# A change to a kernel

A Trainium2 kernel in raw Bass. Each change is traced through the code before it is run; then its result is given, and at the end why.

## The inputs

From the reference program:

~~~python
kernel_name = 'mk_decoder_preln_d2_seqx_r8_edf5b8'
~~~

The reference program's inputs, by name, type and shape:

~~~text
x: float32 [64, 64, 128]
ctx_1024: float32 [64, 64, 128]
L0_attn_wq: float32 [128, 128]
L0_attn_bq: float32 [128]
L0_attn_wk: float32 [128, 128]
L0_attn_bk: float32 [128]
L0_attn_wv: float32 [128, 128]
L0_attn_bv: float32 [128]
L0_attn_wo: float32 [128, 128]
L0_attn_bo: float32 [128]
L0_xattn_igate_kernel: float32 [384, 4]
L0_xattn_igate_bias: float32 [4]
L0_xattn_fgate_kernel: float32 [384, 4]
L0_xattn_fgate_bias: float32 [4]
L0_xattn_outnorm_scale: float32 [128]
L0_ffn_sW1: float32 [1, 128, 512]
L0_ffn_sb1: float32 [1, 512]
L0_ffn_sW2: float32 [1, 512, 128]
L0_ffn_sb2: float32 [1, 128]
L0_ffn_rW1: float32 [15, 128, 256]
L0_ffn_rb1: float32 [15, 256]
L0_ffn_rW2: float32 [15, 256, 128]
L0_ffn_rb2: float32 [15, 128]
L0_ffn_gW: float32 [128, 15]
L0_ffn_gb: float32 [15]
L1_attn_Wq: float32 [128, 128]
L1_attn_Wk: float32 [128, 128]
L1_attn_Wv: float32 [128, 128]
L1_attn_Wo: float32 [128, 128]
L1_xattn_gamma_x: float32 [128]
L1_xattn_beta_x: float32 [128]
L1_xattn_gamma_l: float32 [128]
L1_xattn_beta_l: float32 [128]
L1_xattn_Wq: float32 [128, 512]
L1_xattn_Wkv: float32 [128, 1024]
L1_xattn_Wo: float32 [512, 128]
L1_ffn_phi: float32 [128, 64, 32]
L1_ffn_W: float32 [64, 128, 128]
L1_ffn_b: float32 [64, 128]
~~~

## The kernel

This version passes the check below. Parts that the changes do not touch are left out, as marked.

~~~python
from contextlib import ExitStack
import numpy as np
import concourse.bass as bass
from concourse import mybir
from concourse.alu_op_type import AluOpType as ALU
ACT = mybir.ActivationFunctionType
F32 = mybir.dt.float32
BF16 = mybir.dt.bfloat16
F32R = mybir.dt.float32r
AX = mybir.AxisListType.X
P = 128
B, S, D = 64, 64, 128
NT = B * S // P
# ... lines 14 to 60 left out
def load_and_norm(nc, g, io):
# ... lines 62 to 64 left out
    with Mem(nc, "ld") as m:
# ... lines 66 to 134 left out
        def _(act):
# ... lines 136 to 143 left out
            def turn(t, u):
# ... lines 145 to 151 left out
                at = bass.ds(t * P, P)
                act.activation(g["xnT"][:, at], bank[:, 0:P], ACT.Copy).then_inc(copied, 1)
                act.activation(g["ctxT"][:, at], bank[:, P:2 * P], ACT.Copy).then_inc(copied, 1)
                act.activation(g["cnT"][:, at], bank[:, 2 * P:3 * P], ACT.Identity, bias=g["gbx"][:, 1:2],
# ... lines 156 to 222 left out
def attention(nc, g, io, layer):
# ... lines 224 to 226 left out
    with Mem(nc, f"at{layer}") as m:
# ... lines 228 to 254 left out
        s_done, maxed, exped, centred, c_exped = (m.sem(n) for n in ("s_done", "maxed", "exped", "centred", "c_exped"))
        summed, inverted, probs_ready = m.sem("summed"), m.sem("inverted"), m.sem("probs_ready")
# ... lines 257 to 269 left out
        def _(pe):
# ... lines 271 to 273 left out
            def turn(t, u):
# ... lines 275 to 313 left out
                if has(k):
# ... lines 315 to 318 left out
                    for c in range(4):
                        for b in range(PER):
                            for par in range(2):
                                j = 2 * c + par
                                at = 16 * (1 - par)
                                mm = pe.matmul(p_o[32 * c:32 * c + 32, b * S:(b + 1) * S], vblk[:, v, b, j, at:at + 32],
# ... lines 325 to 332 left out
                if has(k):
                    pe.wait_ge(q_ready, k + 1)
                    pe.wait_ge(kblk_ready, k + 1)
                    for hf in range(2):
                        if has(k - 1):
                            pe.wait_ge(centred if hf else exped, k)
# ... lines 339 to 345 left out
        def _(dve):
            dve.memset(vblk[:, :, :, :, :], 0.0).then_inc(zeroed, 1)
            dve.wait_ge(consts_in, 16 * len(loads))
            def turn(t, u):
                k, v = t + 1, (u + 1) % R
                if has(k):
# ... lines 352 to 359 left out
                    dve.tensor_tensor(pr[:, v, half:].rearrange("p (h k) -> p h k", h=HH), scores[1],
                                      col_bc(small[:, v, 0, HH:NH], S), ALU.add).then_inc(centred, 1)
# ... lines 362 to 373 left out
                if has(k):
                    dve.wait_ge(c_exped, k + 1)
                    dve.tensor_reduce(small[:, v, 1, HH:NH], pr[:, v, half:].rearrange("p (h k) -> p h k", h=HH), AX, ALU.add).then_inc(summed, 1)
# ... lines 377 to 388 left out
                if has(k):
                    dve.wait_ge(summed, k + 1)
# ... lines 391 to 428 left out
        def _(act):
            act.wait_ge(consts_in, 16 * len(loads))
            act.wait_ge(zeroed, 1)
            def turn(t, u):
# ... lines 433 to 441 left out
                if has(k):
# ... lines 443 to 449 left out
                    act.wait_ge(centred, k + 1)
# ... lines 451 to 492 left out
        same, tri = m.sb("same", [P, P]), m.sb("tri", [P, P])
# ... lines 494 to 758 left out
CS, CE = FF // P, FF_R // P
# ... lines 760 to 762 left out
def experts(nc, g, io):
# ... lines 764 to 768 left out
    with Mem(nc, "ff") as m:
# ... lines 770 to 783 left out
        for lo in range(0, NE, EG):
# ... lines 785 to 787 left out
            for e in range(lo, hi):
                at = slice(CE * (e - lo), CE * (e - lo + 1))
                into = whole[:, (len(pieces) - 1) % 2]
                w_loads[-1].append((into[:, 0, at, :], io["L0_ffn_rW1"][e].rearrange("i (c f) -> i c f", c=CE)))
                w_loads[-1].append((into[:, 1, at, :], io["L0_ffn_rW2"][e].rearrange("(c f) d -> f c d", c=CE)))
# ... lines 793 to 926 left out
        def split_weights(dve, i):
            at = pieces[i]
            n = at.stop - at.start
            dve.wait_ge(w_rounded, 2 * (i + 1))
            for a, (low, high) in enumerate(((w1l, w1h), (w2l, w2h))):
                dve.tensor_tensor(low[:, at, :], whole[:, i % 2, a, 0:n, :], high[:, at, :].bitcast(F32), ALU.subtract).then_inc(w_split, 1)
# ... lines 933 to 1007 left out
        def _(act):
            act.wait_ge(consts_in, 16 * len(loads))
            act.wait_ge(zeroed, 3)
            def round_weights(i):
                at = pieces[i]
                n = at.stop - at.start
                act.wait_ge(w_in[i], 16 * len(w_loads[i]))
                for a, high in enumerate((w1h, w2h)):
                    act.activation(high[:, at, :], whole[:, i % 2, a, 0:n, :], ACT.Copy).then_inc(w_rounded, 1)
# ... lines 1017 to 1062 left out
XH, XD = 8, 64
XU = XH // 2
def cross_attention(nc, g, io):
    R = 4
    K = 2 * S
    with Mem(nc, "xa") as m:
# ... lines 1069 to 1107 left out
        def _(pe):
# ... lines 1109 to 1129 left out
            def turn(t, u):
# ... lines 1131 to 1166 left out
                if has(t):
# ... lines 1168 to 1171 left out
                    for b in range(PER):
                        for i in range(XU):
                            for h in range(2):
                                at = (2 * i + h) * XD
                                mm = pe.matmul(p_o[XD * h:XD * h + XD, i * P + b * S:i * P + (b + 1) * S], vv[:, u, b, at:at + XD],
# ... lines 1177 to 1310 left out
CW = 256
# ... lines 1312 to 1314 left out
TU = 2
UNITS = NT // TU
NU = CHUNKS * UNITS
# ... lines 1318 to 1321 left out
def soft_experts(nc, g, io, out):
    LEAD_LOGITS, LEAD_COMB, LEAD_TURN, LEAD_EXP, LEAD_NORM, LEAD_SLOTS, LEAD_Y = 36, 20, 19, 19, 3, 2, 1
# ... lines 1324 to 1331 left out
    with Mem(nc, "sm") as m:
# ... lines 1333 to 1338 left out
        top, peak, other = m.sb("top", [P, TU, CW]), m.sb("peak", [P, 2, CW]), m.sb("other", [S, CW])
# ... lines 1340 to 1353 left out
        peak_step, nmax_made, decay_made, decayed = (m.sem(n) for n in ("peak_step", "nmax_made", "decay_made", "decayed"))
        combed, turned, turn_copied = m.sem("combed"), m.sem("turned"), m.sem("turn_copied")
        centred, exped, summed, z_done, rz_made, normed = (
            m.sem(n) for n in ("centred", "exped", "summed", "z_done", "rz_made", "normed"))
# ... lines 1358 to 1363 left out
        def at(i, lead):
            j = i + lead
            return j if 0 <= j < NU else None
        def parts(j):
            return j // UNITS, j % UNITS
        steps = range(-LEAD_LOGITS, NU + 1)
        fold_before = {c * UNITS - LEAD_NORM + LEAD_LOGITS + 1: c + 1 for c in range(CHUNKS)}
# ... lines 1371 to 1374 left out
        with nc.Block() as block:
            @block.sync
            def _(sync):
                def phi_load(c):
                    sync.wait_ge(l_done, UNITS * (c - 1))
                    sync.dma_start(phi[:, c % 2, :], phi_d[c]).then_inc(phi_in[c % 2], 16)
                def w_load(c):
                    if c >= 2:
                        sync.wait_ge(y_done, 2 * UNITS * (c - 1))
                        sync.wait_ge(y_copied, 2 * UNITS * (c - 1))
# ... lines 1385 to 1401 left out
                n = UNITS // PIECES
# ... lines 1403 to 1408 left out
            def _(pe):
                for i in steps:
                    n = i + LEAD_LOGITS
                    j = at(i, LEAD_LOGITS)
                    if j is not None:
# ... lines 1414 to 1432 left out
                    j = at(i, LEAD_TURN)
                    if j is not None:
# ... lines 1435 to 1437 left out
                        for q in range(CQ):
                            for a in range(TU):
                                mm = pe.transpose(p_e[:, (q * TU + a) * P:(q * TU + a + 1) * P],
                                                  comb[:, j % 2, a, q * P:(q + 1) * P], g["ident"][:, :])
                        mm.then_inc(turned, 1)
                    j = at(i, LEAD_NORM)
                    if j is not None and j % UNITS == 0:
                        c = j // UNITS
                        if c == 0:
                            pe.wait_ge(fold_in, 16)
                        else:
                            pe.wait_ge(rz_made, c)
                        pe.wait_ge(summed, UNITS * (c + 1))
                        pe.wait_ge(l_copied, min(n, NU))
                        for a in range(TU):
                            mm = pe.matmul(p_l[(n + 1) % 2][:, 0:CW], fold[:, :], zsum[:, c % 2, a, :], start=a == 0, stop=a == TU - 1)
                        mm.then_inc(z_done, 1)
                    j = at(i, LEAD_SLOTS)
                    if j is not None:
                        c, u = parts(j)
                        if j == 0:
                            pe.wait_ge(xt_copied, NT // 4)
                        else:
                            pe.wait_ge(s_copied, 2 * j)
                        pe.wait_ge(normed, j + 1)
                        for a in range(TU):
                            for b in range(PER):
                                half = slice(b * S, (b + 1) * S)
                                mm = pe.matmul(p_s[b][:, a * CW:(a + 1) * CW], xn[half, u * TU + a, :],
                                               logits[half, j % RING_L, a, :], start=True, stop=True)
                        mm.then_inc(s_done, 1)
                    j = at(i, LEAD_Y)
                    if j is not None:
                        c, u = parts(j)
                        if u == 0:
                            pe.wait_ge(w_in[c % 2], 16 * (1 + P // SP) * (c // 2 + 1))
                        pe.wait_ge(s_copied, 2 * (j + 1))
                        for a in range(TU):
                            if j > 0:
                                pe.wait_ge(y_copied, 2 * (j - 1) + a + 1)
                            for b in range(PER):
                                for q in range(CQ):
                                    for k in range(P // SP):
                                        n_ = (P // SP) * q + k
                                        mm = pe.matmul(p_y[a][SP * k:SP * (k + 1), (b * CQ + q) * D:(b * CQ + q + 1) * D],
                                                       sT[:, j % 2, a, b, n_ * SP:(n_ + 1) * SP], w[:, c % 2, n_, :], start=True, stop=True)
                            mm.then_inc(y_done, 1)
                    j = at(i, 0)
                    if j is not None:
                        pe.wait_ge(turn_copied, j + 1)
                        if j > 0:
                            pe.wait_ge(acc_made, TU * j)
                        pe.wait_ge(y_copied, 2 * (j + 1))
                        for a in range(TU):
                            for q in range(CQ):
                                for b in range(PER):
                                    mm = pe.matmul(p_o[b * S:(b + 1) * S, a * E1:a * E1 + D + 1], combT[:, j % RING_C, q, a, b * S:(b + 1) * S],
                                                   yy[:, j % 2, a * PER + b, q, 0:D + 1], start=q == 0, stop=q == CQ - 1)
                        mm.then_inc(o_done, 1)
            @block.vector
            def _(dve):
                dve.memset(nmax[:, 0, :], -LOWEST).then_inc(set_up, 1)
                dve.memset(acc[:, :, :], 0.0).then_inc(set_up, 1)
                dve.memset(yy[:, :, :, :, D:D + 1], 1.0).then_inc(set_up, 1)
                dve.wait_ge(set_up, 3)
                for i in steps:
                    j = at(i, 0)
                    if j is not None:
                        c, u = parts(j)
                        for a in range(TU):
                            dve.wait_ge(y_done, 2 * j + a + 1)
                            if j >= 2:
                                dve.wait_ge(o_done, j - 1)
                            dve.tensor_tensor(yy[:, j % 2, a * PER:(a + 1) * PER, :, 0:D],
                                              p_y[a][:, :].rearrange("p (b q e) -> p b q e", b=PER, q=CQ),
                                              wb[:, c % 2, :, :].unsqueeze(1).to_broadcast([P, PER, CQ, D]), ALU.add).then_inc(y_copied, 1)
                    j = at(i, LEAD_NORM)
                    if j is not None and j % UNITS == 0:
                        c = j // UNITS
                        dve.wait_ge(z_done, c + 1)
# ... lines 1518 to 1523 stand in the diff
                        both = p_l[j % 2][:, :].rearrange("p (a s) -> p a s", a=TU)
                        dve.wait_ge(l_done, j + 1)
                        if u == 0 and c >= 2:
                            dve.wait_ge(nmax_made, c - 1)
# ... lines 1528 to 1534 stand in the diff
                            dve.tensor_tensor(top[:, :, :], both, top[:, :, :], ALU.max).then_inc(topped, 1)
                        if u == UNITS - 1:
                            pk = peak[:, c % 2, :]
                            dve.wait_ge(row_maxed, j + 1)
                            if c > 0:
                                dve.wait_ge(nmax_made, c)
                            dve.tensor_tensor(nmax[:, c + 1, :], nmax[:, c, :], rmax[:, c % 2, :], ALU.min).then_inc(nmax_made, 1)
                            dve.wait_ge(topped, j + 1)
                            if c >= 2:
                                dve.wait_ge(centred, UNITS * (c - 1))
# ... lines 1545 to 1556 stand in the diff
                        if j == 0:
                            dve.wait_ge(kept, 16)
                        dve.tensor_copy(combT[:, j % RING_C, :, :, :].rearrange("p q a t -> p (q a t)"), p_e[:, :]).then_inc(turn_copied, 1)
                    j = at(i, -1)
                    if j is not None:
                        c, u = parts(j)
                        dve.wait_ge(o_done, j + 1)
                        if u == 0:
                            dve.wait_ge(decayed, c + 1)
                        if c > 0:
                            dve.wait_ge(acc_made, TU * (j - UNITS + 1))
                        for a in range(TU):
                            t = u * TU + a
                            dve.scalar_tensor_tensor(acc[:, t, :], acc[:, t, :], decay[:, c, t:t + 1], p_o[:, a * E1:a * E1 + D + 1],
                                                     ALU.mult, ALU.add).then_inc(acc_made, 1)
                        if c == CHUNKS - 1:
                            tiles = slice(u * TU, (u + 1) * TU)
                            dve.wait_ge(acc_made, TU * (j + 1))
                            dve.reciprocal(total[:, tiles], acc[:, tiles, D:D + 1].rearrange("p t a -> p (t a)")).then_inc(total_made, 1)
                            if u == 0:
                                dve.wait_ge(x_in, 16)
                            dve.wait_ge(total_made, u + 1)
                            for a in range(TU):
                                t = u * TU + a
                                dve.scalar_tensor_tensor(acc[:, t, 0:D], acc[:, t, 0:D], total[:, t:t + 1], x_back[:, t, :],
                                                         ALU.mult, ALU.add).then_inc(out_made, 1)
                    j = at(i, LEAD_NORM)
                    if j is not None:
                        c, u = parts(j)
                        dve.wait_ge(rz_made, c + 1)
                        dve.wait_ge(summed, j + 1)
                        here = logits[:, j % RING_L, :, :]
                        dve.tensor_tensor(here, here, row_bc(rz[:, :], TU), ALU.mult).then_inc(normed, 1)
            @block.gpsimd
            def _(pool):
                for i in steps:
                    j = at(i, LEAD_EXP)
                    if j is not None:
                        c, u = parts(j)
                        z = zsum[:, c % 2, :, :]
                        pool.wait_ge(exped, j + 1)
                        if u == 0:
                            if c >= 2:
                                pool.wait_ge(z_done, c - 1)
                            pool.tensor_copy(z, logits[:, j % RING_L, :, :]).then_inc(summed, 1)
                        else:
                            pool.wait_ge(summed, j)
                            pool.tensor_tensor(z, z, logits[:, j % RING_L, :, :], ALU.add).then_inc(summed, 1)
                    j = at(i, LEAD_COMB)
# ... lines 1606 to 1615 stand in the diff
                    n = i + LEAD_LOGITS
                    j = at(i, LEAD_EXP)
                    if j is not None:
                        act.wait_ge(centred, j + 1)
                        here = logits[:, j % RING_L, :, :].rearrange("p a s -> p (a s)")
                        act.activation(here, here, ACT.Exp).then_inc(exped, 1)
                    j = at(i, LEAD_COMB)
                    if j is not None:
                        c, u = parts(j)
                        if u == 0:
                            act.wait_ge(nmax_made, c + 1)
                            act.wait_ge(decay_made, c + 1)
                            act.activation(decay[:, c, :], decay[:, c, :], ACT.Exp).then_inc(decayed, 1)
                        act.wait_ge(l_copied, j + 1)
                        if j >= 2:
                            act.wait_ge(turned, j - 1)
                        for a in range(TU):
                            t = u * TU + a
                            op = act.activation(comb[:, j % 2, a, :], logits[:, j % RING_L, a, :], ACT.Exp, bias=nmax[:, c + 1, t:t + 1])
                        op.then_inc(combed, 1)
                    j = at(i, LEAD_TURN)
                    if j is not None and j >= UNITS:
                        act.wait_ge(turned, j + 1)
                        if j >= RING_C:
                            act.wait_ge(o_done, j - RING_C + 1)
                        act.activation(combT[:, j % RING_C, :, :, :].rearrange("p q a t -> p (q a t)"), p_e[:, :], ACT.Copy).then_inc(turn_copied, 1)
                    if n < NT // 4:
                        act.wait_ge(xt_done, n + 1)
                        act.activation(xn[:, 4 * n:4 * n + 4, :].rearrange("p t d -> p (t d)"), (p_s + p_y)[n % 4][:, :], ACT.Copy).then_inc(xt_copied, 1)
                    j = at(i, LEAD_SLOTS)
                    if j is not None:
                        act.wait_ge(s_done, j + 1)
                        if j >= 2:
                            act.wait_ge(y_done, 2 * (j - 1))
                        for b in range(PER):
                            act.activation(sT[:, j % 2, :, b, :], p_s[b][:, :].rearrange("p (a s) -> p a s", a=TU), ACT.Copy).then_inc(s_copied, 1)
                    j = at(i, LEAD_LOGITS)
                    if j is not None:
                        act.wait_ge(topped, j + 1)
                        if j >= RING_L:
                            act.wait_ge(s_done, j - RING_L + 1)
                        act.activation(logits[:, j % RING_L, :, :].rearrange("p a s -> p (a s)"), p_l[j % 2][:, :], ACT.Copy).then_inc(l_copied, 1)
def program(nc, io, out):
    USED.clear()
    with Mem(nc, "g") as m:
        g = {}
        g["ident"] = m.sb("ident", [P, P])
        g["gbx"] = m.sb("gbx", [P, 2])
        g["gbl"] = m.sb("gbl", [P, 2])
        g["neghalf"] = m.sb("neghalf", [P, 4])
        g["eps"] = m.sb("eps", [P, 4])
        g["gate"] = m.sb("gate", [P, GATES])
        g["carries"] = 0
        g["xnT"] = m.sb("xnT", [P, NT * P])
        g["phi"] = m.sb("phi", [P, 2, CW])
        with Mem(nc, "early") as early:
            g["xs"] = early.sb("xs", [P, NT, D])
            g["ctxT"] = early.sb("ctxT", [P, NT * P])
            g["cnT"] = early.sb("cnT", [P, NT * P])
            load_and_norm(nc, g, io)
            attention(nc, g, io, 0)
            mlstm(nc, g, io)
            clear_semaphores(nc)
            experts(nc, g, io)
            attention(nc, g, io, 1)
            clear_semaphores(nc)
            cross_attention(nc, g, io)
        soft_experts(nc, g, io, out)
def shape_constants():
    p = np.arange(P)
    k = np.arange(S)
    later = k[None, :] > (p % S)[:, None]
    c = {"c_ident": np.eye(P)}
    c["c_heads"] = (p // HD)[:, None] == np.arange(NH)[None, :]
    c["c_causal"] = np.where(later, -1e9, 0.0)
    slopes = (2.0 ** (-8.0 * np.arange(1, NH + 1) / NH)).astype(np.float32)
    alike = (p // S)[:, None] == (p // S)[None, :]
    c["c_same"] = alike
    c["c_tri"] = alike & (p[:, None] <= p[None, :])
    c["c_diag"] = (p % S)[:, None] == k[None, :]
# ... lines 1696 to 1764 left out
~~~

## The check

Each version is built for the chip and then run in the instruction-level simulator with its race detector on. The run must end, and the outputs must be finite and agree with the reference within bounds. A version can fail by a data race, a semaphore race, a deadlock, NaN or inf, wrong values, a read of memory that it has not written, or a refusal by the build. The simulator fills memory that was never written with NaN and refuses most reads of bytes that still belong to an earlier tile. The race detector takes semaphore waits and drains, with what follows from them, as order. Queue order serves between TensorE's matmuls and transposes, except in the row-tile case below; on another engine it does not order a compute instruction's write after an earlier compute instruction's read, whatever the distance. It also counts as data races, when nothing orders them, two engines on one PSUM bank and 32-partition quadrant, reads included; two matmuls from different row tiles of one tiling mode into one bank and quadrant; and two Pool instructions in which different Q7 cores both read or both write the same 16 partitions, the cores being counted from each operand's start partition. A wait on an engine's compute instruction covers its earlier compute instructions. Most reads of SBUF or PSUM bytes last written under another tensor's name are refused, padding included.

## Change 1, to the kernel above

~~~diff
--- before.py
+++ after.py
@@ -1518,6 +1518,12 @@
                         if c > 0:
                             dve.wait_ge(normed, UNITS * c)
                         dve.reciprocal(rz[:, :], p_l[(i + LEAD_LOGITS + 1) % 2][:, 0:CW]).then_inc(rz_made, 1)
+                    j = at(i, LEAD_COMB)
+                    if j is not None and j % UNITS == 0:
+                        c = j // UNITS
+                        pk = peak[:, c % 2, :]
+                        dve.wait_ge(peak_step, 4 * c + 2)
+                        dve.tensor_tensor(pk[0:S, :], pk[0:S, :], other[:, :], ALU.max).then_inc(peak_step, 1)
                     j = at(i, LEAD_LOGITS)
                     if j is not None:
                         c, u = parts(j)
@@ -1528,7 +1534,7 @@
                         dve.tensor_reduce(rmax[:, c % 2, u * TU:(u + 1) * TU], both, AX, ALU.max, negate=True).then_inc(row_maxed, 1)
                         if u == 0:
                             if c > 0:
-                                dve.wait_ge(peak_step, 4 * c)
+                                dve.wait_ge(peak_step, 4 * c - 3)
                             dve.tensor_copy(top[:, :, :], both).then_inc(topped, 1)
                         else:
                             dve.wait_ge(topped, j)
@@ -1545,12 +1551,6 @@
                             dve.tensor_tensor(pk, top[:, 0, :], top[:, 1, :], ALU.max).then_inc(peak_step, 1)
                             dve.wait_ge(nmax_made, c + 1)
                             dve.tensor_tensor(decay[:, c, :], nmax[:, c + 1, :], nmax[:, c, :], ALU.subtract).then_inc(decay_made, 1)
-                            dve.wait_ge(peak_step, 4 * c + 1)
-                            dve.tensor_copy(other[:, :], pk[S:P, :]).then_inc(peak_step, 1)
-                            dve.wait_ge(peak_step, 4 * c + 2)
-                            dve.tensor_tensor(pk[0:S, :], pk[0:S, :], other[:, :], ALU.max).then_inc(peak_step, 1)
-                            dve.wait_ge(peak_step, 4 * c + 3)
-                            dve.tensor_copy(pk[S:P, :], pk[0:S, :]).then_inc(peak_step, 1)
                     j = at(i, LEAD_TURN)
                     if j is not None and j < UNITS:
                         dve.wait_ge(turned, j + 1)
@@ -1606,10 +1606,24 @@
                     if j is not None:
                         c, u = parts(j)
                         if u == 0:
+                            pk = peak[:, c % 2, :]
+                            pool.wait_ge(peak_step, 4 * c + 3)
+                            if c > 0:
+                                pool.wait_ge(summed, UNITS * c)
+                            pool.tensor_copy(pk[S:P, :], pk[0:S, :]).then_inc(peak_step, 1)
                             pool.wait_ge(peak_step, 4 * (c + 1))
                         pool.wait_ge(combed, j + 1)
                         here = logits[:, j % RING_L, :, :]
                         pool.tensor_tensor(here, here, row_bc(peak[:, c % 2, :], TU), ALU.subtract).then_inc(centred, 1)
+                    j = at(i, LEAD_LOGITS)
+                    if j is not None and j % UNITS == UNITS - 1:
+                        c = j // UNITS
+                        pk = peak[:, c % 2, :]
+                        pool.wait_ge(peak_step, 4 * c + 1)
+                        if c > 0:
+                            pool.wait_ge(centred, UNITS * c)
+                        pool.tensor_copy(other[:, :], pk[S:P, :]).then_inc(peak_step, 1)
+                        pool.wait_ge(peak_step, 4 * c + 2)
             @block.scalar
             def _(act):
                 for i in steps:
~~~

### Trace

1. The hunks in order.
- DVE gets a block at LEAD_COMB for units with `j % UNITS == 0`: wait `peak_step` 4c+2, then max of `pk[0:S]` with `other`, adding to `peak_step`.
- The DVE wait before the unit-0 overwrite of `top` goes from 4c to 4c-3.
- Three DVE ops (copy to `other`, max, copy back to `pk[S:P]`) and their waits leave the u = 15 block.
- Pool at LEAD_COMB, u = 0, gets waits on `peak_step` 4c+3 and on `summed`, then the copy `pk[S:P] <- pk[0:S]`.
- Pool gets a block at LEAD_LOGITS, u = 15: waits on 4c+1 and on `centred`, the copy `other <- pk[S:P]`, and a wait on 4c+2.

2. Schedule. NT = 32, TU = 2, so UNITS = 16. Unit 15 of chunk c meets LEAD_LOGITS at i = 16c+15-36 = 16c-21. Unit 0 meets LEAD_COMB at i = 16c-20. For c = 0 these are -21 and -20, for c = 1 they are -5 and -4, and for c = 3 they are 27 and 28. The last chunk also has both, since its j stays below NU. The steps start at -36, so no block is skipped.

3. Counts on `peak_step`. For chunk c, DVE `tensor_tensor(pk, top...)` makes 4c+1. Pool waits 4c+1 and makes 4c+2. DVE waits 4c+2 and makes 4c+3. Pool waits 4c+3 and makes 4c+4, then waits `4 * (c + 1)`. Inside a chunk each increment follows a wait on the one before. For c = 0 the values are 1, 2, 3, 4; for c = 1 they are 5, 6, 7, 8.

4. Across chunks: can DVE's increment to 4c+1 overtake Pool's increment to 4c, now that the wait on 4c is gone? Pool makes 4c at step 16(c-1)-20 = 16c-36, and DVE adds its next at step 16c-21. The direct wait there is only `centred >= UNITS * (c - 1)`, which covers chunk c-2 and is not enough alone.
For c >= 2, i = 16c-21 is at least 11. DVE opens that step with `wait_ge(y_done, 2 * j + a + 1)`, j = i. That product comes from PE step i-1, after `wait_ge(s_copied, 2 * (j + 1))`. The matching ACT copies are in ACT step i-2, behind `act.wait_ge(centred, j + 1)` with value i+18 = 16c-3. This is at least 16(c-1)+1, so Pool has issued a subtraction of chunk c-1, behind its own wait on `peak_step` 4c. The order holds.

5. The same for c = 1, DVE step -5. The y path has not started. In step -6 DVE waited `turned` 14. PE's transpose of j = 13 reads `comb`, which ACT writes at step -7 after its `centred` wait of 13, well past the first subtraction of chunk 0. The PE wait tying `turned` to `combed` sits among left-out lines (1435 to 1437); the PE wait on `l_copied` before rewriting `p_l` is left out too, at lines 1417 to 1418. Either one carries the order; the unchanged transpose must be ordered after `comb` in any case. The diff removes neither.

6. `top`. The unit-0 copy overwrites what the pk maximum of chunk c-1 read. That maximum is increment 4(c-1)+1 = 4c-3, exactly the new wait. Unit 0 of chunk c comes at i = 16c-36, the step in which DVE's new COMB block for chunk c-1 has just waited for 4(c-1)+2 = 4c-2. The wait is already met by ordered increments.

7. `other`. Pool writes it at 4c+2. The last reader is the DVE maximum 4(c-1)+3, on which Pool waited before its copy back. DVE reads after its wait on 4c+2. All [64, 256] values are written under that name before the read, for c = 0 as well.

8. `pk`. Pool reads `pk[S:P]` after 4c+1. DVE rewrites only partitions 0-63, after 4c+2. Pool then writes 64-127 after 4c+3, its own earlier read of them having been waited for. The subtraction reads both halves after 4(c+1). Slot c % 2 is reused by chunk c+2, whose maximum waits `centred` 16(c+1), meaning every subtraction of chunk c is done. The earlier full write at 4c+1 precedes the in-place maximum through 4c+2.

9. Q7 cores. The Trainium skill's GPSIMD reference warns that consecutive Pool instructions are no barrier between cores. The copy to `other` reads partitions 64-127 with cores 0-3, counted from its start partition, while a full-height op reads them with cores 4-7.
- Before it: at step 16c-21 the COMB subtraction is j = 16c-1, bringing `centred` to 16c, and `pool.wait_ge(centred, UNITS * c)` waits for exactly that. It covers the EXP addition earlier in the queue. For c = 0, EXP j = -2 and COMB j = -1 give nothing.
- After it: `pool.wait_ge(peak_step, 4 * c + 2)` holds the next EXP addition.

10. The copy back writes 64-127 with cores 0-3. The op before it is the EXP addition at step 16c-20, j = 16c-1, writing `zsum` over all partitions and making `summed` 16c. `pool.wait_ge(summed, UNITS * c)` waits for it. For c = 0 EXP has j = -1, so there is none. The wait on 4(c+1) separates the subtraction that follows. Does either new wait ask for a Pool increment later in its own queue? No; 16c is reached just above in both cases.

11. Deadlock. Pool at the end of step 16c-21 needs DVE's LOGITS block of that step. DVE's waits up to there ask, among others, for `y_done` of PE step 16c-22 and for `l_done` of PE's own LOGITS block, the first in its step; nothing there needs the new Pool copy.
DVE at step 16c-20 then waits for Pool's copy, which needs `combed` 16c from ACT step 16c-21. ACT needs `turned` 16c-2 (PE step 16c-22), `centred` 16c-1 (Pool step 16c-22), and in step 16c-22 `topped` 16c+15, made by DVE in that step. For c = 1, PE in step -6 needs DVE's TURN copies through step -7 only, while DVE stands at -4. ACT's SLOTS at 16c-22 needs `normed` 16c-19 through PE, made at DVE step 16c-23. Every dependency points back in steps.
The NORM block with `z_done` falls on i = 16c-3, which is 13 modulo 16, while the new DVE block is at 12, so they never share a step. PE's `summed` demand 16(c+1) is met by Pool step 16c-4, whose new `peak_step` wait for chunk c+1 is on DVE's COMB block of that same step, with no `z_done` before it.

12. Legality and neighbours. Both Pool copies are SBUF to SBUF, 64 partitions, start partitions 0 and 64; no PSUM is involved. The DVE maximum has both SBUF inputs starting at partition 0, so the two-quadrant hang rule in the Trainium skill's VectorE page does not apply. The DVE chain `nmax`, `decay` keeps its own waits on `nmax_made`; the removed waits guarded only `pk`, `other` and `top`. Names `j`, `c` and `pk` are reassigned before each later use. No buffer grows.

13. Weighing. The arithmetic on the peak is unchanged and only its engine and place move. The riskiest new access is Pool's shifted read of `pk[S:P]` beside full-height Pool work; it closes with `pool.wait_ge(centred, UNITS * c)` before and the wait on 4c+2 after. The next risk is the cross-chunk increment order on `peak_step`, closed through ACT's `centred` wait, with the c = 1 case leaning on a left-out PE wait. The forecast is a pass.

Verdict before the run: it passes the check (chance of passing: 88 in 100).

### Result

The version passed the check. It also gave the right result on a Trainium2 chip.

## Why change 1 passed

A near version failed with a data race:

~~~text
RaceCondition: Serialization hazard (Pool instruction with Q7 core 4 reading SBUF partitions 64-79 then Pool instruction with Q7 core 0 reading SBUF partitions 64-79): the earlier instruction is Pool instruction #1206 and engine Pool is only synchronized with Pool instructions through #1204 when the current instruction issues; two Q7 cores both reading, or both writing, the same 16 SBUF partitions at the same time can corrupt data and hang the Pool engine (seen on trn2 hardware). Make the Pool engine wait for the earlier instruction's completion before it issues the current one.
Earlier instruction:
[cut]
~~~

From that version to this one:

~~~diff
--- before.py
+++ after.py
@@ -1609,4 +1609,6 @@
                             pk = peak[:, c % 2, :]
                             pool.wait_ge(peak_step, 4 * c + 3)
+                            if c > 0:
+                                pool.wait_ge(summed, UNITS * c)
                             pool.tensor_copy(pk[S:P, :], pk[0:S, :]).then_inc(peak_step, 1)
                             pool.wait_ge(peak_step, 4 * (c + 1))
@@ -1619,5 +1621,8 @@
                         pk = peak[:, c % 2, :]
                         pool.wait_ge(peak_step, 4 * c + 1)
+                        if c > 0:
+                            pool.wait_ge(centred, UNITS * c)
                         pool.tensor_copy(other[:, :], pk[S:P, :]).then_inc(peak_step, 1)
+                        pool.wait_ge(peak_step, 4 * c + 2)
             @block.scalar
             def _(act):
~~~

The easiest place to break is Pool's shifted read `pool.tensor_copy(other[:, :], pk[S:P, :])`. Its operand starts at partition 64, so core 0 reads partitions 64-79, which core 4 reads in any full-height Pool op. The GPSIMD skill page says consecutive Pool instructions are no barrier between cores; the message and the stated check make two cores reading the same 16 partitions a fault.

At step 16c-21 the op just before is the subtraction for j = 16c-1, which makes `centred` 16c, and `pool.wait_ge(centred, UNITS * c)` waits for exactly that. With c = 1 this is 16 at step -5. With c = 0 no Pool compute precedes the copy.

The near version lacked this wait. Its message, core 4 reading 64-79 and then core 0 reading 64-79, fits only the copy with source `pk[S:P, :]` as the later instruction; the subtraction is the likely earlier one, #1206. After the copy, `pool.wait_ge(peak_step, 4 * c + 2)` holds the next full-height addition. The write into `pk[S:P, :]` is ordered after the last `zsum` addition by `pool.wait_ge(summed, UNITS * c)`. The run did not reach a report on either of these two; removing each alone was not run.

The trace in hindsight. The forecast was right. Step 9 decided it, with the copy's cores 0-3 against the full-height cores 4-7 and `centred` 16c; step 10 did the same for the write side.

Step 11 is too strong in "Every dependency points back in steps": some stay within one step, such as Pool's wait on `peak_step` 4c+1 in step 16c-21, met by DVE's LOGITS block of that step. No dependency that the step lists points forward: Pool's wait on 4c+2 is met by its own copy to `other`, and DVE's `y_done` wait in step 16c-20 comes from PE step 16c-21, fed by ACT step 16c-22.

Step 5 rested on left-out PE waits for the c = 1 order of `peak_step`; the pass settles that doubt for the simulator's race detector.

To carry over. When a partition-shifted copy moves onto Pool, count the Q7 cores from each operand's start partition and find a completion wait both before and after it against neighbouring full-height Pool ops, for reads as well as writes.
